# A change to a kernel

A Trainium2 kernel in raw Bass. Each change is traced through the code before it is run; then its result is given, and at the end why.

## The inputs

The reference program's inputs, by name, type and shape:

~~~text
x: float32 [16, 256, 512]
ctx_1024: float32 [16, 256, 256]
mask_BxS2_bf1: bool [16, 256]
L0_xattn_Wq: float32 [512, 2048]
L0_xattn_Wk: float32 [256, 1024]
L0_xattn_Wv: float32 [256, 1024]
L0_xattn_Wo: float32 [2048, 512]
L0_ffn_gate_w: float32 [32, 512]
L0_ffn_gate_bias: float32 [32]
L0_ffn_w1: float32 [32, 512, 256]
L0_ffn_w2: float32 [32, 256, 512]
L0_ffn_w3: float32 [32, 512, 256]
L0_ffn_shared_gate: float32 [512, 512]
L0_ffn_shared_up: float32 [512, 512]
L0_ffn_shared_down: float32 [512, 512]
~~~

## The kernel

This version passes the check below. Parts that the changes do not touch are left out, as marked.

~~~python
from collections import deque
from contextlib import ExitStack
import numpy as np
import concourse.bass as bass
import concourse.mybir as mybir
F32, F16, U32, U8 = mybir.dt.float32, mybir.dt.float16, mybir.dt.uint32, mybir.dt.uint8
ALU = mybir.AluOpType
ACT = mybir.ActivationFunctionType
AX = mybir.AxisListType
P = 128
B, T, D = 16, 256, 512
S, DC = 256, 256
HEADS, KV, HD = 16, 8, 128
PAIR = HEADS // KV
E, TOPK, GROUPS, TOPG = 32, 4, 4, 2
F, FS = 256, 512
ROUTE_SCALE = 2.0
CAP = 2 * (2 * 256 * TOPK // E)
N = B * T
EPG = E // GROUPS
TB, SB, KD, KC, FB, FSB = T // P, S // P, D // P, DC // P, F // P, FS // P
TURNS = B * KV
assert CAP == P
W_S = 64.0
X_S = 64.0
C_S = 16.0
V_S = 16.0
P_S = 1024.0
HS_S = 64.0
HE_S = 16.0
MASKED = 1e30
LN_EPS = 1e-5
SCORE_SCALE = 1.0 / float(np.sqrt(np.float32(HD)))
class Signal:
    def __init__(self, handle):
        self.handle, self.value = handle, 0
class Queue:
    def __init__(self):
        self.steps, self.seen = [], {}
    def wait(self, *marks):
        for mark in marks:
            if mark is None:
                continue
            signal, value = mark
            if self.seen.get(id(signal), 0) < value:
                self.seen[id(signal)] = value
                self.steps.append(lambda eng, h=signal.handle, v=value: eng.wait_ge(h, v))
    def do(self, build, signal=None, by=1):
        if signal is None:
            self.steps.append(build)
            return None
        self.steps.append(lambda eng, h=signal.handle: build(eng).then_inc(h, by))
        signal.value += by
        return (signal, signal.value)
    def run(self, eng):
        for step in self.steps:
            step(eng)
class Split:
    def __init__(self, hi, lo):
        self.hi, self.lo = hi, lo
    def __getitem__(self, at):
        return Split(self.hi[at], self.lo[at])
def build(nc, x, ctx_t, mask, mask_cols, wq, wk, wv, wo, gate_t, gate_bias, w1, w2, w3,
          shared_gate, shared_up, shared_down, out):
    stack = ExitStack()
    with stack:
        def sbuf(name, shape, dt=F32):
            return stack.enter_context(nc.sbuf_tensor(name, [P] + list(shape), dt))
        def split(name, shape):
            both = sbuf(name, [2] + list(shape), F16)
            if len(shape) == 1:
                return Split(both[:, 0, :], both[:, 1, :])
            return Split(both[:, 0], both[:, 1])
        def signal(name):
            return Signal(stack.enter_context(nc.semaphore(name)))
        xn2_rows = nc.dram_tensor("xn2_rows", (N + CAP, D), F32, kind="Internal").ap()
        slot_table = nc.dram_tensor("slot_table", (CAP * E, 2), U32, kind="Internal").ap()
# ... lines 78 to 88 left out
        sd_s = split("sd_s", [FSB, D])
        gate_s = split("gate_s", [KD, E])
        CHUNK = 2048
        weight_in = [sbuf(f"weight_in{n}", [CHUNK]) for n in range(2)]
        x_in = [sbuf(f"x_in{n}", [TB, D]) for n in range(2)]
        normed = sbuf("normed", [TB, D])
        xn_t = [split(f"xn_t{n}", [KD, T]) for n in range(2)]
        ctx_in = sbuf("ctx_in", [KC, S])
        ctx_s = [split(f"ctx_s{n}", [KC, S]) for n in range(2)]
        mask_in = sbuf("mask_in", [S], U8)
# ... lines 99 to 104 left out
        probs = sbuf("probs", [PAIR * TB, S])
# ... lines 106 to 109 left out
        p_rows = sbuf("p_rows", [2, PAIR * TB, S], F16)
        p_both = sbuf("p_both", [2, PAIR * TB, SB, P], F16)
# ... lines 112 to 116 left out
        rstd = sbuf("rstd", [TB])
        minus_half = sbuf("minus_half", [TB])
        x1 = sbuf("x1", [TB, D])
        xn2 = sbuf("xn2", [TB, D])
        xn2_t = split("xn2_t", [KD, T])
        tanh_g = sbuf("tanh_g", [T])
        gated = sbuf("gated", [T])
        hidden = sbuf("hidden", [T])
        h_t = split("h_t", [FSB, T])
# ... lines 126 to 137 left out
        chosen = sbuf("chosen", [TB, TOPK])
        expert_no = sbuf("expert_no", [E])
        one_hot = sbuf("one_hot", [TB, TOPK, E])
# ... lines 141 to 153 left out
        ident = sbuf("ident", [P])
        blank = sbuf("blank", [E, 2], U32)
        EW = KD * 2 * F + FB * D
        AHEAD = 3
# ... lines 158 to 167 left out
        def bank(name):
            return stack.enter_context(nc.psum_tensor(name, [P, 512], F32))
# ... lines 170 to 174 left out
        bank_free = {}
        use = [1]
        def filler_bank():
            return f"fill{use[0]}", ps_fill[use[0]]
        sync, pool, act, dve, pe = (Queue() for _ in range(5))
        consts = signal("consts")
        pe_query, pe_key, pe_score, pe_trans = (signal(n) for n in ("pe_query", "pe_key", "pe_score", "pe_trans"))
        pe_head, pe_out, pe_fill = signal("pe_head"), signal("pe_out"), signal("pe_fill")
# ... lines 183 to 192 left out
        out_rows, out_xn2 = signal("out_rows"), signal("out_xn2")
# ... lines 194 to 198 left out
        dve_low, turned = signal("dve_low"), signal("turned")
        out_blank = signal("out_blank")
        mark = {}
        def load(signal_, dst, src, *after):
            sync.wait(*after)
            return sync.do(lambda e: e.dma_start(dst, src), signal_, 16)
        def product(dst, a, b, first, last):
            pe.do(lambda e: e.matmul(dst, a.hi, b.hi, start=first, stop=False))
            pe.do(lambda e: e.matmul(dst, a.hi, b.lo, start=False, stop=False))
            final = lambda e: e.matmul(dst, a.lo, b.hi, start=False, stop=last)
            return final
        def products(dst, pairs, sig=None, first=True, last=True):
            for n, (a, b) in enumerate(pairs):
                final = product(dst, a, b, first and n == 0, last and n == len(pairs) - 1)
                end = n == len(pairs) - 1
                m = pe.do(final, sig if end else None)
            return m
        def split_psum(src, dst, scale, ready, vector_scale=None):
            s = scale if vector_scale is None else vector_scale
            act.wait(ready)
            hi = act.do(lambda e: e.activation(dst.hi, src, ACT.Copy, scale=s), act_hi)
            dve.wait(hi)
            return dve.do(lambda e: e.scalar_tensor_tensor(dst.lo, src, s, dst.hi, ALU.mult, ALU.subtract), dve_lo)
        def split_sbuf(src, dst, scale, ready, free=None, on_act=False):
            if on_act:
                act.wait(ready, free)
                hi = act.do(lambda e: e.activation(dst.hi, src, ACT.Copy, scale=scale), act_hi)
            else:
                pool.wait(ready, free)
                hi = pool.do(lambda e: e.tensor_scalar(dst.hi, src, scale, 1.0, ALU.mult, ALU.mult), pool_hi)
            dve.wait(ready, free, hi)
            return dve.do(lambda e: e.scalar_tensor_tensor(dst.lo, src, scale, dst.hi, ALU.mult, ALU.subtract), dve_lo)
        side = deque()
        def begin(name, pieces):
            side.append((name, pieces))
        def piece():
            if side and next(side[0][1], "end") == "end":
                side.popleft()
                piece()
        def finish(name):
            while any(n == name for n, _ in side):
                _, pieces = side.popleft()
                for _ in pieces:
                    pass
        def constants():
            pool.do(lambda e: e.memset(ident[:, :], 0.0), consts)
            pool.do(lambda e: e.memset(earlier[:, :], 1.0), consts)
            pool.do(lambda e: e.memset(lower[:, :, :], 1.0), consts)
            pool.do(lambda e: e.memset(xn2[:, 0, :], 0.0), consts)
            pool.do(lambda e: e.memset(blank[:, :, 1], 0), consts)
            m = pool.do(lambda e: e.memset(minus_half[:, :], -0.5), consts)
            pool.wait(m)
            pool.do(lambda e: e.affine_select(out=ident[:, :], in_=ident[:, :], compare_op=ALU.not_equal, fill=1.0,
                                              base=0, pattern=[[-1, P]], channel_multiplier=1), consts)
            pool.do(lambda e: e.affine_select(out=earlier[:, :], in_=earlier[:, :], compare_op=ALU.is_gt, fill=0.0,
                                              base=0, pattern=[[1, P]], channel_multiplier=-1), consts)
            pool.do(lambda e: e.affine_select(out=lower[:, :, :], in_=lower[:, :, :], compare_op=ALU.is_gt, fill=0.0,
                                              base=0, pattern=[[1, GROUPS], [-1, GROUPS]], channel_multiplier=0), consts)
            pool.do(lambda e: e.memset(ones[:, :], 1.0), consts)
            pool.do(lambda e: e.memset(taken[:, :], 0.0), consts)
            pool.do(lambda e: e.iota(expert_no[:, :], pattern=[[1, E]], base=0, channel_multiplier=0,
                                     allow_small_or_imprecise_dtypes=True), consts)
            m = pool.do(lambda e: e.iota(blank[:, :, 0], pattern=[[0, E]], base=N, channel_multiplier=1), consts)
            mark["consts"] = m
            for q in (pool, dve, pe, act):
                q.wait(m)
            act.do(lambda e: e.activation(prob_sum[:, 0:TB], minus_half[:, :], ACT.Exp), act_fn)
        def small_inputs():
            load(in_const, mask_cols_in[:, :], mask_cols)
            load(in_const, bias_row[:, :], gate_bias.broadcast_to([P, E]))
            dve.wait((in_const, in_const.value))
            m = dve.do(lambda e: e.tensor_scalar(value_scale[:, :], mask_cols_in[:, :], V_S / (W_S * C_S), None, ALU.mult),
                       dve_route)
            act.wait(m)
            dve.wait(m)
        def blank_rows():
            load(out_blank, slot_table.rearrange("(p e) c -> p (e c)", e=E), blank[:, :, :].rearrange("p e c -> p (e c)"),
                 mark["consts"])
            load(out_blank, xn2_rows[N:N + CAP, :], xn2[:, 0, :])
            load(out_blank, out[N:N + CAP, :], xn2[:, 0, :])
            mark["blank"] = (out_blank, out_blank.value)
        weight_jobs = []
        def weight_job(name, dst, src, rows, cols):
            weight_jobs.append((name, dst, src, rows, cols))
        def rows_of(w):
            return w.rearrange("(k p) n -> p k n", p=P)
        def plan_weights():
            weight_job("wk", wk_s, rows_of(wk), KC, KV * HD)
            weight_job(("wq", 0), wq_s[:, :, 0:512], rows_of(wq)[:, :, 0:512], KD, 512)
            weight_job("wv", wv_s, rows_of(wv), KC, KV * HD)
            for c in range(4):
                if c:
                    weight_job(("wq", c), wq_s[:, :, c * 512:(c + 1) * 512], rows_of(wq)[:, :, c * 512:(c + 1) * 512], KD, 512)
                weight_job(("wo", c), wo_s[:, 4 * c:4 * c + 4, :], rows_of(wo)[:, 4 * c:4 * c + 4, :], 4, D)
            weight_job("gate", gate_s, rows_of(gate_t), KD, E)
            weight_job("sg", sg_s, rows_of(shared_gate), KD, FS)
            weight_job("su", su_s, rows_of(shared_up), KD, FS)
            weight_job("sd", sd_s, rows_of(shared_down), FSB, D)
# ... lines 297 to 305 left out
        def prepare_weight():
            n = prepared[0]
            name, dst, src, rows, cols = weight_jobs[n]
            buf = weight_in[n % 2][:, 0:rows * cols].rearrange("p (k n) -> p k n", k=rows)
            prepared[0] += 1
            for k in range(rows):
                mark[name] = mark["weight_free", n % 2] = split_sbuf(buf[:, k], dst[:, k], W_S, mark["in", name], on_act=k % 2 == 0)
                if k < rows - 1:
                    yield
            load_weight()
            yield
        def load_x(b):
            mark["x", b] = load(in_x[b % 2], x_in[b % 2][:, :, :],
                                x[b * T:(b + 1) * T, :].rearrange("(t p) d -> p t d", p=P), mark.get(("x1", b - 2)))
        def load_ctx(b):
            mark["ctx_in", b] = load(in_ctx, ctx_in[:, :, :], ctx_t[:, b * S:(b + 1) * S].rearrange("(k p) s -> p k s", p=P),
                                     mark.get(("ctx", b - 1)))
        def prepare_ctx(b):
            mark["ctx", b] = split_sbuf(ctx_in[:, :, :], ctx_s[b % 2], C_S, mark["ctx_in", b],
                                        mark.get(("key_pe", (b - 1) * KV - 1)))
        def load_mask(b):
            mark["mask_in", b] = load(in_mask, mask_in[:, :], mask[b:b + 1, :].broadcast_to([P, S]),
                                      mark.get(("mask", b - 1)))
        def prepare_mask(b):
            pool.wait(mark["mask_in", b], mark.get(("max", (b - 1) * KV - 1)))
            mark["mask", b] = pool.do(lambda e: e.tensor_scalar(mask_add[b % 2][:, :], mask_in[:, :], -1.0, MASKED,
                                                                ALU.add, ALU.mult), pool_mask)
        def layer_norm(src, dst, ready, free):
            dve.wait(ready, mark.get("rstd"))
            for t in range(TB):
                m = dve.do(lambda e, t=t: e.bn_stats(stats[:, t, :], src[:, t, :]), dve_stats)
                if t < TB - 1:
                    yield
            dve.wait(m)
            for t in range(TB):
                m = dve.do(lambda e, t=t: e.bn_aggr(mean_var[:, t, :], stats[:, t, :]), dve_stats)
            pool.wait(m, mark.get("normed_last"))
            m = pool.do(lambda e: e.tensor_scalar(var_eps[:, :], mean_var[:, :, 1], LN_EPS, 1.0, ALU.add, ALU.mult), pool_rstd)
            pool.wait(m)
            m = mark["rstd"] = pool.do(lambda e: e.tensor_tensor(rstd[:, :], var_eps[:, :], minus_half[:, :], ALU.pow), pool_rstd)
            yield
            yield
            dve.wait(m, *free)
            for t in range(TB):
                mark["normed_last"] = dve.do(lambda e, t=t: e.tensor_scalar(
                    dst[:, t, :], src[:, t, :], mean_var[:, t, 0:1], rstd[:, t:t + 1], ALU.subtract, ALU.mult), dve_normed)
        def transpose_rows(src, dst, t, ready, free, scale):
            fill, ps = filler_bank()
            pe.wait(ready, bank_free.get(fill))
            for k in range(KD):
                m = pe.do(lambda e, k=k: e.transpose(ps[:, k * P:(k + 1) * P], src[:, t, k * P:(k + 1) * P], ident[:, :]),
                          pe_fill if k == KD - 1 else None)
            act.wait(*free)
            r = split_psum(ps[:, :].rearrange("p (k t) -> p k t", k=KD), dst[:, :, t * P:(t + 1) * P], scale, m)
            bank_free[fill] = r
            return r
        def query(i, h):
            b, g = divmod(i, KV)
            pe.wait(mark["xn_t", b], mark["wq", g // 2], bank_free.get("query"))
            n = (g * PAIR + h) * HD
            m = products(ps_query[:, h * T:(h + 1) * T],
                         [(wq_s[:, k, n:n + HD], xn_t[b % 2][:, k, :]) for k in range(KD)],
                         pe_query if h == PAIR - 1 else None)
            if h < PAIR - 1:
                return
            act.wait(mark.get(("score_pe", i - 1)))
            mark["query_pe", i] = m
            mark["query", i] = bank_free["query"] = split_psum(ps_query[:, :], q_t, 1.0 / (W_S * X_S), m)
        def key(i):
            b, g = divmod(i, KV)
            pe.wait(mark["ctx", b], mark["wk"], bank_free.get("fill0"))
            m = products(ps_fill[0][:, 0:S], [(wk_s[:, k, g * HD:(g + 1) * HD], ctx_s[b % 2][:, k, :]) for k in range(KC)], pe_key)
            mark["key_pe", i] = m
            act.wait(mark.get(("score_pe", i - 1)))
            mark["key", i] = bank_free["fill0"] = split_psum(ps_fill[0][:, 0:S], k_t, 1.0 / (W_S * C_S), m)
        def value(b, half, s):
            cols = slice(half * 512, (half + 1) * 512)
            fill, ps = filler_bank()
            pe.wait(mark["ctx", b], mark["wv"], bank_free.get(fill))
            m = products(ps[:, :], [(ctx_s[b % 2][:, k, s * P:(s + 1) * P], wv_s[:, k, cols]) for k in range(KC)], pe_fill)
            act.wait(mark.get(("head_pe", (b - 1) * KV - 1)))
            n = b * SB + s
            mark["value", b, half, s] = bank_free[fill] = split_psum(
                ps[:, :], v_s[b % 2][:, s, cols], None, m, vector_scale=value_scale[:, n:n + 1])
        def scores(i):
            pe.wait(mark["query", i], mark["key", i], bank_free.get("score"))
            for h in range(PAIR):
                for t in range(TB):
                    c = h * T + t * P
                    m = products(ps_score[h][:, t * S:(t + 1) * S], [(q_t[:, c:c + P], k_t)],
                                 pe_score if t == TB - 1 else None)
                mark["score_pe", i, h] = m
            mark["score_pe", i] = m
        def softmax_exp(i):
            b = i // KV
            dve.wait(mark["mask", b], mark.get(("low", i - 1)), mark.get(("norm", i - 1)))
            for c in range(PAIR * TB):
                h, t = divmod(c, TB)
                dve.wait(mark["score_pe", i, h])
                m = dve.do(lambda e, c=c, h=h, t=t: e.tensor_tensor_reduce(
                    out=probs[:, c, :], in0=ps_score[h][:, t * S:(t + 1) * S], in1=mask_add[b % 2][:, :],
                    scale=-SCORE_SCALE, scalar=3e38, op0=ALU.add, op1=ALU.min, accum_out=neg_max[:, c:c + 1]), dve_max)
                act.wait(m)
                a = act.do(lambda e, c=c: e.activation(probs[:, c, :], probs[:, c, :], ACT.Exp, bias=neg_max[:, c:c + 1],
                                                       scale=-1.0, accum_out=prob_sum[:, c:c + 1]), act_exp)
            mark["max", i] = bank_free["score"] = m
            mark["exp", i] = a
        def softmax_norm(i):
            dve.wait(mark["exp", i], mark.get(("norm", i - 1)))
            r = dve.do(lambda e: e.reciprocal(prob_inv[:, :], prob_sum[:, :]), dve_inv)
            dve.wait(r)
            r = dve.do(lambda e: e.tensor_scalar(prob_scale[:, :], prob_inv[:, :], P_S, None, ALU.mult), dve_inv)
            pool.wait(r, mark.get(("probs", i - 1)))
            for c in range(PAIR * TB):
                mark["norm", i, c] = pool.do(lambda e, c=c: e.tensor_scalar(
                    p_rows[:, 0, c, :], probs[:, c, :], prob_scale[:, c:c + 1], 1.0, ALU.mult, ALU.mult), pool_norm)
            mark["norm", i] = mark["norm", i, PAIR * TB - 1]
            dve.wait(r)
        def softmax_low(i, cs):
            for c in cs:
                dve.wait(mark["norm", i, c])
                mark["low", i] = dve.do(lambda e, c=c: e.scalar_tensor_tensor(
                    p_rows[:, 1, c, :], probs[:, c, :], prob_scale[:, c:c + 1], p_rows[:, 0, c, :], ALU.mult, ALU.subtract),
                    dve_low)
        def transpose_probs(i):
            sync.wait(mark["norm", i], mark["low", i], mark.get(("head_pe", i - 1)), mark.get(("probs", i - 1)))
            mark["probs", i] = sync.do(lambda e: e.dma_start_transpose(
                p_both[:, :, :, :, :].rearrange("p h c s t -> p (h c s) t"),
                p_rows[:, :, :, :].rearrange("p h c s -> p (h c s)")), turned, 16)
        def attend(i):
            b, g = divmod(i, KV)
            pe.wait(mark["probs", i], mark["value", b, g // 4, 0], mark["value", b, g // 4, 1], bank_free.get("head"))
            m = products(ps_head[:, :], [(v_s[b % 2][:, s, g * HD:(g + 1) * HD], p_t[s]) for s in range(SB)], pe_head)
            mark["head_pe", i] = m
            act.wait(mark.get(("out_pe", i - 1)))
            mark["head", i] = bank_free["head"] = split_psum(ps_head[:, :], o_t, 1.0 / P_S, m)
        def project(i):
            b, g = divmod(i, KV)
            pe.wait(mark["head", i], mark["wo", g // 2], bank_free.get("out") if g == 0 else None)
            for t in range(TB):
                m = products(ps_out[t][:, :], [(o_t[:, h * T + t * P:h * T + (t + 1) * P], wo_s[:, g * PAIR + h, :])
                                               for h in range(PAIR)],
                             pe_out if t == TB - 1 else None, first=g == 0, last=g == KV - 1)
            mark["out_pe", i] = m
        def residual(b):
            dve.wait(mark["out_pe", b * KV + KV - 1], mark["x", b], mark.get(("rows_out", b - 1)))
            for t in range(TB):
                m = dve.do(lambda e, t=t: e.scalar_tensor_tensor(x1[:, t, :], ps_out[t][:, :], 1.0 / (V_S * W_S),
                                                                 x_in[b % 2][:, t, :], ALU.mult, ALU.add), dve_residual)
                mark["x1", b] = bank_free["out"] = m
                yield
        def gate(b):
            fill, ps = filler_bank()
            pe.wait(mark["xn2_t", b], mark["gate"], bank_free.get(fill))
            for t in range(TB):
                m = products(ps[:, t * E:(t + 1) * E],
                             [(xn2_t[:, k, t * P:(t + 1) * P], gate_s[:, k, :]) for k in range(KD)],
                             pe_fill if t == TB - 1 else None)
            act.wait(m)
            m = act.do(lambda e: e.activation(exp_neg[:, :, :], ps[:, 0:TB * E].rearrange("p (t e) -> p t e", e=E),
                                              ACT.Exp, scale=-1.0 / (W_S * X_S)), act_fn)
            bank_free[fill] = mark["exp_neg", b] = m
        def chain(build_):
            m = dve.do(build_, dve_route)
            dve.wait(m)
            return m
# ... lines 472 to 516 left out
            def count_uses(e):
                with nc.allow_low_precision(reason="0 and 1 are exact in float16"):
                    return e.reduce_sum(uses[:, :, :], one_hot[:, :, :, :].rearrange("p t k e -> p t e k"), AX.X)
# ... lines 520 to 541 left out
        def rank(b):
            fill, ps = filler_bank()
            pe.wait(mark["uses", b], bank_free.get(fill))
            for t in range(TB):
                for u in range(t + 1):
                    pe.do(lambda e, t=t, u=u: e.matmul(ps[:, t * E:(t + 1) * E], (earlier if u == t else ones)[:, :],
                                                       uses[:, u, :], start=u == 0, stop=u == t))
            for u in range(TB):
                m = pe.do(lambda e, u=u: e.matmul(ps[:, TB * E:(TB + 1) * E], ones[:, :], uses[:, u, :], start=u == 0,
                                                  stop=u == TB - 1), pe_fill if u == TB - 1 else None)
            mark["rank_pe", b] = m
        def place(b):
            fill, ps = filler_bank()
            dve.wait(mark["rank_pe", b])
            chain(lambda e: e.tensor_tensor(position[:, :, :], ps[:, 0:TB * E].rearrange("p (t e) -> p t e", e=E),
                                            taken[:, :].unsqueeze(1).broadcast_to([P, TB, E]), ALU.add))
            bank_free[fill] = chain(lambda e: e.tensor_tensor(taken[:, :], ps[:, TB * E:(TB + 1) * E], taken[:, :], ALU.add))
        def find_slots(b):
            yield from pick(position, my_position)
            chain(lambda e: e.scalar_tensor_tensor(slot_f[:, :, :], my_position[:, :, :], float(E), chosen[:, :, :],
                                                   ALU.mult, ALU.add))
            mark["slot", b] = dve.do(lambda e: e.tensor_copy(slot_at[b % 2][:, :, :], slot_f[:, :, :]), dve_route)
            yield
        def record(b):
# ... lines 566 to 574 left out
            mark["scattered", b] = m
        def swiglu(g_psum, u_psum, dst, scale, ready, free):
            k = 1.0 / (W_S * X_S)
            act.wait(ready, mark.get("glu_last"))
            m = act.do(lambda e: e.activation(tanh_g[:, :], g_psum, ACT.Tanh, scale=0.5 * k), act_fn)
            dve.wait(m)
            m = dve.do(lambda e: e.scalar_tensor_tensor(gated[:, :], tanh_g[:, :], 1.0, g_psum, ALU.add, ALU.mult), dve_glu)
            dve.wait(m, *free)
            m = dve.do(lambda e: e.scalar_tensor_tensor(dst, gated[:, :], 0.5 * k * k * scale, u_psum, ALU.mult, ALU.mult), dve_glu)
            mark["glu_last"] = m
            return m
        def shared_up_part(b, f):
            fill, ps = filler_bank()
            pe.wait(mark["xn2_t", b], mark["sg"], mark["su"], bank_free.get(fill))
            for n, w in enumerate((sg_s, su_s)):
                m = products(ps[:, n * T:(n + 1) * T], [(w[:, k, f * P:(f + 1) * P], xn2_t[:, k, :]) for k in range(KD)],
                             pe_fill if n else None)
            mark["xn2_t_read", b] = m
            m = swiglu(ps[:, 0:T], ps[:, T:2 * T], hidden[:, :], HS_S, m, [mark.get("hidden_read")])
            bank_free[fill] = m
            pool.wait(m, mark.get(("shared_pe", b - 1)))
            m = pool.do(lambda e: e.tensor_scalar(h_t.hi[:, f, :], hidden[:, :], 1.0, 1.0, ALU.mult, ALU.mult), pool_hi)
            pool.wait(m)
            mark["hidden", b] = mark["hidden_read"] = pool.do(
                lambda e: e.tensor_tensor(h_t.lo[:, f, :], hidden[:, :], h_t.hi[:, f, :], ALU.subtract), pool_hi)
        def shared_down_part(b, t):
            fill, ps = filler_bank()
            pe.wait(mark["hidden", b], mark["sd"], bank_free.get(fill))
            m = products(ps[:, :], [(h_t[:, f, t * P:(t + 1) * P], sd_s[:, f, :]) for f in range(FSB)], pe_fill)
            mark["shared_pe", b] = m
            dve.wait(m, mark["x1", b])
            m = bank_free[fill] = dve.do(lambda e: e.scalar_tensor_tensor(
                x1[:, t, :], ps[:, :], 1.0 / (HS_S * W_S), x1[:, t, :], ALU.mult, ALU.add), dve_residual)
            r = b * T + t * P
            mark["rows_out", b] = load(out_rows, out[r:r + P, :], x1[:, t, :], m)
        def normalise_x(b):
            yield from layer_norm(x_in[b % 2], normed, mark["x", b], [mark.get(("xn_t", b - 1))])
            mark["normed", b] = mark["normed_last"]
            yield
        def x_t(b, t):
            mark["xn_t", b] = transpose_rows(normed, xn_t[b % 2], t, mark["normed", b],
                                             [mark.get(("query_pe", (b - 1) * KV - 1))], X_S)
        def normalise_x1(b):
            yield from layer_norm(x1, xn2, mark["x1", b],
                                  [mark.get(("xn2_out", b - 1)), mark.get(("xn2_t", b - 1)), mark["blank"]])
            m = mark["xn2", b] = mark["normed_last"]
            mark["xn2_out", b] = load(out_xn2, xn2_rows[b * T:(b + 1) * T, :].rearrange("(t p) d -> p t d", p=P),
                                      xn2[:, :, :], m)
            yield
        def xn2_transposed(b, t):
            mark["xn2_t", b] = transpose_rows(xn2, xn2_t, t, mark["xn2", b], [mark.get(("xn2_t_read", b - 1))], X_S)
        def fillers(b, j):
            ahead, behind = b + 1 < B, 0 <= b - 1
            a, z = b + 1, b - 1
            none = lambda: None
            table_ = {
                0: [ahead and (lambda: value(a, 0, 0)), ahead and (lambda: value(a, 0, 1))],
                1: [ahead and (lambda: value(a, 1, 0)), ahead and (lambda: value(a, 1, 1))],
                2: [behind and (lambda: xn2_transposed(z, 0)), behind and (lambda: xn2_transposed(z, 1))],
                3: [behind and (lambda: gate(z)), behind and (lambda: shared_up_part(z, 0))],
                4: [ahead and (lambda: x_t(a, 0)), behind and (lambda: shared_up_part(z, 1))],
                5: [ahead and (lambda: x_t(a, 1)), behind and (lambda: shared_up_part(z, 2))],
                6: [behind and (lambda: (rank(z), place(z))), behind and (lambda: shared_up_part(z, 3))],
                7: [behind and (lambda: shared_down_part(z, 0)), behind and (lambda: shared_down_part(z, 1))],
            }
            return [f or none for f in table_[j]]
        def begin_side_work(b, j):
            ahead, behind = b + 1 < B, 0 <= b - 1
            if j == 1:
                finish("residual")
                if behind:
                    begin("x1 normed", normalise_x1(b - 1))
                if ahead:
                    load_x(b + 1)
                    load_mask(b + 1)
            if j == 2 and ahead:
                prepare_mask(b + 1)
                begin("x normed", normalise_x(b + 1))
            if j == 4 and b + 2 < B:
                load_ctx(b + 2)
        before_fillers = {2: "x1 normed", 4: "x normed", 6: "chosen"}
        def prologue():
            plan_weights()
            load_x(0)
            load_ctx(0)
            load_weight()
            load_weight()
            load_mask(0)
            constants()
            begin("x", normalise_x(0))
            finish("x")
            for t in range(TB):
                use[0] = t
                x_t(0, t)
            prepare_ctx(0)
            begin("wk", prepare_weight())
            finish("wk")
            key(0)
            begin("wq", prepare_weight())
            finish("wq")
            for h in range(PAIR):
                query(0, h)
            prepare_mask(0)
            small_inputs()
            blank_rows()
            load_ctx(1)
        prepare_at = {0: 2, 2: 2, 4: 2, 6: 2, 7: 1, 8: 1, 9: 1}
        def attention():
            for i in range(TURNS + 1):
# ... lines 684 to 690 left out
                    scores(i)
                    softmax_exp(i)
                if i == 0:
                    for half in range(2):
                        for s in range(SB):
                            use[0] = 1 - s
                            value(0, half, s)
                    prepare_ctx(1)
                if i + 1 < TURNS:
                    key(i + 1)
# ... lines 701 to 703 left out
                    softmax_norm(i)
                if j in before_fillers:
                    finish(before_fillers[j])
                first, second = fillers(b, j) if i < TURNS else (lambda: None,) * 2
                use[0] = 1
                first()
                if i < TURNS and b and j == 3:
# ... lines 711 to 730 left out
                piece()
                if prepare_at.get(i, 0):
                    finish("weight")
                if i < TURNS and j == 7:
                    if b:
                        finish("slots")
                        record(b - 1)
# ... lines 738 to 747 left out
        def load_expert(e_):
            up, down = expert_views(e_)
            after = [mark.get(("expert_split", e_ - AHEAD)), mark["query_pe", TURNS - 1], mark["key_pe", TURNS - 1]]
            sig = in_expert[e_ % AHEAD]
            load(sig, up[:, :, 0:F], w1[e_].rearrange("(p k) n -> p k n", p=P), *after)
            load(sig, up[:, :, F:2 * F], w3[e_].rearrange("(p k) n -> p k n", p=P))
            mark["expert_in", e_] = load(sig, down, w2[e_].rearrange("(p k) n -> p k n", p=P))
        def prepare_expert(e_, part):
            src, dst = expert_in[e_ % AHEAD], expert_w[e_ % AHEAD]
            third = EW // 3
            at = slice(part * third, (part + 1) * third)
            free = [mark.get(("expert_y_pe", e_ - AHEAD)), mark["out_pe", TURNS - 1]]
            if part < 2:
                act.wait(mark["expert_in", e_], *free)
                m = act.do(lambda e: e.activation(dst.hi[:, at], src[:, at], ACT.Copy, scale=W_S), act_hi)
            else:
                pool.wait(mark["expert_in", e_], *free)
                m = pool.do(lambda e: e.tensor_scalar(dst.hi[:, at], src[:, at], W_S, 1.0, ALU.mult, ALU.mult), pool_hi)
            dve.wait(mark["expert_in", e_], m, *free)
            mark["expert_split", e_] = dve.do(lambda e: e.scalar_tensor_tensor(
                dst.lo[:, at], src[:, at], W_S, dst.hi[:, at], ALU.mult, ALU.subtract), dve_lo)
        def load_table():
# ... lines 770 to 773 left out
            mark["slot_weight"] = dve.do(lambda e: e.tensor_scalar(slot_weight[:, :], table[:, :, 1].bitcast(F32),
                                                                   1.0 / (HE_S * W_S), None, ALU.mult), dve_route)
            act.wait(mark["slot_weight"])
        def gather(e_):
            pool.wait(mark.get(("rows_pe", e_ - 3)), mark["xn2_out", B - 1], mark["x1", B - 1], mark["x1", B - 2])
            mark["gathered", e_] = pool.do(lambda e: e.indirect_dma_start(
                rows_in[e_ % 3], None, xn2_rows, bass.IndirectOffsetOnAxis(ap=table[:, e_, 0:1], axis=0),
                bounds_check=N + CAP - 1, oob_is_err=True), gathered[e_ % 3], 16)
        def expert_rows(e_):
            rows = rows_in[e_ % 3].rearrange("c (p k) -> c k p", k=KD)
            ps = ps_fill[e_ % 2]
            pe.wait(mark["gathered", e_], bank_free.get(f"fill{e_ % 2}"))
            for k in range(KD):
                m = pe.do(lambda e, k=k: e.transpose(ps[:, k * P:(k + 1) * P], rows[:, k, :], ident[:, :]),
                          pe_fill if k == KD - 1 else None)
            mark["rows_pe", e_] = m
            act.wait(mark.get(("expert_up_pe", e_ - 2)), mark["query_pe", TURNS - 1])
            mark["rows_t", e_] = bank_free[f"fill{e_ % 2}"] = split_psum(
                ps[:, :].rearrange("p (k c) -> p k c", k=KD), rows_t[e_ % 2][:, :, 0:P], X_S, m)
        def expert_up(e_):
            ps = ps_score[e_ % 2]
            w = expert_w[e_ % AHEAD][:, 0:KD * 2 * F]
            pe.wait(mark["rows_t", e_], mark["expert_split", e_], bank_free.get(f"up{e_ % 2}"), bank_free.get("score"))
            m = products(ps[:, :], [(rows_t[e_ % 2][:, k, 0:P], w[:, k * 2 * F:(k + 1) * 2 * F]) for k in range(KD)], pe_score)
            mark["expert_up_pe", e_] = m
# ... lines 799 to 811 left out
        def expert_down(e_):
            ps = ps_out[e_ % 2]
            w = expert_w[e_ % AHEAD][:, KD * 2 * F:]
            pe.wait(mark["expert_ht", e_], bank_free.get(f"y{e_ % 2}"), bank_free.get("out"))
            m = products(ps[:, :], [(expert_h_t[e_ % 2][:, f, :], w[:, f * D:(f + 1) * D]) for f in range(FB)], pe_out)
            mark["expert_y_pe", e_] = m
            act.wait(m, mark.get(("added", e_ - 4)), mark["sd"])
            m = bank_free[f"y{e_ % 2}"] = act.do(lambda e: e.activation(
                expert_y[e_ % 4], ps[:, :], ACT.Copy, scale=slot_weight[:, e_:e_ + 1]), act_y)
            pool.wait(m, mark.get(("added", e_ - 1)), mark["rows_out", B - 1])
            mark["added", e_] = pool.do(lambda e: e.indirect_dma_start(
                out, bass.IndirectOffsetOnAxis(ap=table[:, e_, 0:1], axis=0), expert_y[e_ % 4], None,
                bounds_check=N + CAP - 1, oob_is_err=True, compute_op=ALU.add), added, 16)
        def tail():
            z = B - 1
            for e_ in range(AHEAD):
                load_expert(e_)
            finish("residual")
            begin("x1 normed", normalise_x1(z))
            finish("x1 normed")
            for t in range(TB):
                use[0] = 1 - t
                xn2_transposed(z, t)
            gate(z)
            begin("chosen", choose(z))
            finish("chosen")
            shared_up_part(z, 0)
            rank(z)
            place(z)
            begin("slots", find_slots(z))
            finish("slots")
            record(z)
            load_table()
            for e_ in range(3):
                gather(e_)
            for f in range(1, FSB):
                use[0] = f % 2
                shared_up_part(z, f)
            for e_ in range(2):
                for part in range(3):
                    prepare_expert(e_, part)
                load_expert(e_ + AHEAD)
            for t in range(TB):
                shared_down_part(z, t)
        def experts():
            for e_ in range(2):
                expert_rows(e_)
                gather(e_ + 3)
            for e_ in range(E + 1):
                if e_ < E:
                    expert_up(e_)
                if e_ >= 1:
                    expert_down(e_ - 1)
                if e_ + 2 < E:
                    prepare_expert(e_ + 2, 0)
                if e_ < E:
                    expert_hidden(e_)
                if e_ + 2 < E:
                    prepare_expert(e_ + 2, 1)
                    prepare_expert(e_ + 2, 2)
                    expert_rows(e_ + 2)
                    if e_ + 5 < E:
                        gather(e_ + 5)
                    if e_ + 2 + AHEAD < E:
                        load_expert(e_ + 2 + AHEAD)
            pool.wait(mark["added", E - 1])
            sync.wait(mark["rows_out", B - 1], mark["xn2_out", B - 1], mark["blank"])
        prologue()
        attention()
        tail()
# ... lines 882 to 888 left out
def kernel(x, ctx_1024, mask_BxS2_bf1, L0_xattn_Wq, L0_xattn_Wk, L0_xattn_Wv, L0_xattn_Wo, L0_ffn_gate_w, L0_ffn_gate_bias,
# ... lines 890 to 906 left out
    args = [nc.dram_tensor(k, a.shape, mybir.dt.from_np(a.dtype), kind="ExternalInput").ap() for k, a in arrays.items()]
    out = nc.dram_tensor("out_rows_dram", (N + CAP, D), F32, kind="ExternalOutput").ap()
# ... lines 909 to 912 left out
~~~

## The check

Each version is built for the chip and then run in the instruction-level simulator with its race detector on. The run must end, and the outputs must be finite and agree with the reference within bounds. A version can fail by a data race, a semaphore race, a deadlock, NaN or inf, wrong values, a read of memory that it has not written, or a refusal by the build. The simulator fills memory that was never written with NaN and refuses most reads of bytes that still belong to an earlier tile.

## Change 1, to the kernel above

~~~diff
--- before.py
+++ after.py
@@ -92,7 +92,11 @@
         weight_in = [sbuf(f"weight_in{n}", [CHUNK]) for n in range(2)]
         x_in = [sbuf(f"x_in{n}", [TB, D]) for n in range(2)]
         normed = sbuf("normed", [TB, D])
-        xn_t = [split(f"xn_t{n}", [KD, T]) for n in range(2)]
+        rows_split = sbuf("rows_split", [2, KD, TB, P], F16)
+        xn_both = [sbuf(f"xn_both{n}", [2, KD, T], F16) for n in range(2)]
+        xn2_both = sbuf("xn2_both", [2, KD, T], F16)
+        xn_t = [Split(both[:, 0, :, :], both[:, 1, :, :]) for both in xn_both]
+        xn2_t = Split(xn2_both[:, 0, :, :], xn2_both[:, 1, :, :])
         ctx_in = sbuf("ctx_in", [KC, S])
         ctx_s = [split(f"ctx_s{n}", [KC, S]) for n in range(2)]
         mask_in = sbuf("mask_in", [S], U8)
@@ -117,8 +121,6 @@
         rstd = sbuf("rstd", [TB])
         minus_half = sbuf("minus_half", [TB])
         x1 = sbuf("x1", [TB, D])
-        xn2 = sbuf("xn2", [TB, D])
-        xn2_t = split("xn2_t", [KD, T])
         tanh_g = sbuf("tanh_g", [T])
         gated = sbuf("gated", [T])
         hidden = sbuf("hidden", [T])
@@ -244,7 +246,7 @@
             pool.do(lambda e: e.memset(ident[:, :], 0.0), consts)
             pool.do(lambda e: e.memset(earlier[:, :], 1.0), consts)
             pool.do(lambda e: e.memset(lower[:, :, :], 1.0), consts)
-            pool.do(lambda e: e.memset(xn2[:, 0, :], 0.0), consts)
+            pool.do(lambda e: e.memset(x1[:, 0, :], 0.0), consts)
             pool.do(lambda e: e.memset(blank[:, :, 1], 0), consts)
             m = pool.do(lambda e: e.memset(minus_half[:, :], -0.5), consts)
             pool.wait(m)
@@ -274,8 +276,8 @@
         def blank_rows():
             load(out_blank, slot_table.rearrange("(p e) c -> p (e c)", e=E), blank[:, :, :].rearrange("p e c -> p (e c)"),
                  mark["consts"])
-            load(out_blank, xn2_rows[N:N + CAP, :], xn2[:, 0, :])
-            load(out_blank, out[N:N + CAP, :], xn2[:, 0, :])
+            load(out_blank, xn2_rows[N:N + CAP, :], x1[:, 0, :])
+            load(out_blank, out[N:N + CAP, :], x1[:, 0, :])
             mark["blank"] = (out_blank, out_blank.value)
         weight_jobs = []
         def weight_job(name, dst, src, rows, cols):
@@ -349,16 +351,21 @@
             for t in range(TB):
                 mark["normed_last"] = dve.do(lambda e, t=t: e.tensor_scalar(
                     dst[:, t, :], src[:, t, :], mean_var[:, t, 0:1], rstd[:, t:t + 1], ALU.subtract, ALU.mult), dve_normed)
-        def transpose_rows(src, dst, t, ready, free, scale):
-            fill, ps = filler_bank()
-            pe.wait(ready, bank_free.get(fill))
-            for k in range(KD):
-                m = pe.do(lambda e, k=k: e.transpose(ps[:, k * P:(k + 1) * P], src[:, t, k * P:(k + 1) * P], ident[:, :]),
-                          pe_fill if k == KD - 1 else None)
-            act.wait(*free)
-            r = split_psum(ps[:, :].rearrange("p (k t) -> p k t", k=KD), dst[:, :, t * P:(t + 1) * P], scale, m)
-            bank_free[fill] = r
-            return r
+        def split_rows(src, ready):
+            for t in range(TB):
+                at = [rows_split[:, h, :, t, :] for h in range(2)]
+                m = split_sbuf(src[:, t, :].rearrange("p (k d) -> p k d", k=KD), Split(*at), X_S, ready, mark.get("rows_turned"))
+                mark["rows_split"] = mark["normed_split"] = m
+                yield
+        def turn(dst, src, *after):
+            sync.wait(mark.get("turned"), *after)
+            m = mark["turned"] = sync.do(lambda e: e.dma_start_transpose(dst, src), turned, 16)
+            return m
+        def turn_rows(both, *free):
+            m = mark["rows_turned"] = turn(both[:, :, :, :].rearrange("p h k (t q) -> p (h k t) q", q=P),
+                                           rows_split[:, :, :, :, :].rearrange("p h k t d -> p (h k t d)"),
+                                           mark["rows_split"], *free)
+            return m
         def query(i, h):
             b, g = divmod(i, KV)
             pe.wait(mark["xn_t", b], mark["wq", g // 2], bank_free.get("query"))
@@ -428,10 +435,9 @@
                     p_rows[:, 1, c, :], probs[:, c, :], prob_scale[:, c:c + 1], p_rows[:, 0, c, :], ALU.mult, ALU.subtract),
                     dve_low)
         def transpose_probs(i):
-            sync.wait(mark["norm", i], mark["low", i], mark.get(("head_pe", i - 1)), mark.get(("probs", i - 1)))
-            mark["probs", i] = sync.do(lambda e: e.dma_start_transpose(
-                p_both[:, :, :, :, :].rearrange("p h c s t -> p (h c s) t"),
-                p_rows[:, :, :, :].rearrange("p h c s -> p (h c s)")), turned, 16)
+            mark["probs", i] = turn(p_both[:, :, :, :, :].rearrange("p h c s t -> p (h c s) t"),
+                                    p_rows[:, :, :, :].rearrange("p h c s -> p (h c s)"),
+                                    mark["norm", i], mark["low", i], mark.get(("head_pe", i - 1)))
         def attend(i):
             b, g = divmod(i, KV)
             pe.wait(mark["probs", i], mark["value", b, g // 4, 0], mark["value", b, g // 4, 1], bank_free.get("head"))
@@ -448,7 +454,7 @@
                              pe_out if t == TB - 1 else None, first=g == 0, last=g == KV - 1)
             mark["out_pe", i] = m
         def residual(b):
-            dve.wait(mark["out_pe", b * KV + KV - 1], mark["x", b], mark.get(("rows_out", b - 1)))
+            dve.wait(mark["out_pe", b * KV + KV - 1], mark["x", b], mark.get(("rows_out", b - 1)), mark["blank"])
             for t in range(TB):
                 m = dve.do(lambda e, t=t: e.scalar_tensor_tensor(x1[:, t, :], ps_out[t][:, :], 1.0 / (V_S * W_S),
                                                                  x_in[b % 2][:, t, :], ALU.mult, ALU.add), dve_residual)
@@ -589,6 +595,8 @@
             for n, w in enumerate((sg_s, su_s)):
                 m = products(ps[:, n * T:(n + 1) * T], [(w[:, k, f * P:(f + 1) * P], xn2_t[:, k, :]) for k in range(KD)],
                              pe_fill if n else None)
+                if n == 0:
+                    yield
             mark["xn2_t_read", b] = m
             m = swiglu(ps[:, 0:T], ps[:, T:2 * T], hidden[:, :], HS_S, m, [mark.get("hidden_read")])
             bank_free[fill] = m
@@ -600,7 +608,10 @@
         def shared_down_part(b, t):
             fill, ps = filler_bank()
             pe.wait(mark["hidden", b], mark["sd"], bank_free.get(fill))
-            m = products(ps[:, :], [(h_t[:, f, t * P:(t + 1) * P], sd_s[:, f, :]) for f in range(FSB)], pe_fill)
+            pairs = [(h_t[:, f, t * P:(t + 1) * P], sd_s[:, f, :]) for f in range(FSB)]
+            products(ps[:, :], pairs[:FSB // 2], last=False)
+            yield
+            m = products(ps[:, :], pairs[FSB // 2:], pe_fill, first=False)
             mark["shared_pe", b] = m
             dve.wait(m, mark["x1", b])
             m = bank_free[fill] = dve.do(lambda e: e.scalar_tensor_tensor(
@@ -608,36 +619,44 @@
             r = b * T + t * P
             mark["rows_out", b] = load(out_rows, out[r:r + P, :], x1[:, t, :], m)
         def normalise_x(b):
-            yield from layer_norm(x_in[b % 2], normed, mark["x", b], [mark.get(("xn_t", b - 1))])
-            mark["normed", b] = mark["normed_last"]
-            yield
-        def x_t(b, t):
-            mark["xn_t", b] = transpose_rows(normed, xn_t[b % 2], t, mark["normed", b],
-                                             [mark.get(("query_pe", (b - 1) * KV - 1))], X_S)
+            yield from layer_norm(x_in[b % 2], normed, mark["x", b], [mark.get("normed_split"), mark.get("xn2_out")])
+            yield
+            yield from split_rows(normed, mark["normed_last"])
+        def turn_x(b):
+            mark["xn_t", b] = turn_rows(xn_both[b % 2], mark.get(("query_pe", (b - 1) * KV - 1)))
         def normalise_x1(b):
-            yield from layer_norm(x1, xn2, mark["x1", b],
-                                  [mark.get(("xn2_out", b - 1)), mark.get(("xn2_t", b - 1)), mark["blank"]])
-            m = mark["xn2", b] = mark["normed_last"]
-            mark["xn2_out", b] = load(out_xn2, xn2_rows[b * T:(b + 1) * T, :].rearrange("(t p) d -> p t d", p=P),
-                                      xn2[:, :, :], m)
-            yield
-        def xn2_transposed(b, t):
-            mark["xn2_t", b] = transpose_rows(xn2, xn2_t, t, mark["xn2", b], [mark.get(("xn2_t_read", b - 1))], X_S)
+            yield from layer_norm(x1, normed, mark["x1", b],
+                                  [mark.get("normed_split"), mark.get("xn2_out")])
+            m = mark["normed_last"]
+            mark["xn2_out"] = load(out_xn2, xn2_rows[b * T:(b + 1) * T, :].rearrange("(t p) d -> p t d", p=P),
+                                      normed[:, :, :], m)
+            yield
+            yield from split_rows(normed, m)
+        def turn_x1(b):
+            mark["xn2_t", b] = turn_rows(xn2_both, mark.get(("xn2_t_read", b - 1)))
         def fillers(b, j):
-            ahead, behind = b + 1 < B, 0 <= b - 1
+            nothing = lambda: None
+            if b == 0:
+                tiles = [(b_, half, s_) for b_ in (0, 1) for half in range(2) for s_ in range(SB)][SB:]
+                return nothing, ((lambda: value(*tiles[j - 1])) if 1 <= j <= len(tiles) else nothing)
             a, z = b + 1, b - 1
-            none = lambda: None
-            table_ = {
-                0: [ahead and (lambda: value(a, 0, 0)), ahead and (lambda: value(a, 0, 1))],
-                1: [ahead and (lambda: value(a, 1, 0)), ahead and (lambda: value(a, 1, 1))],
-                2: [behind and (lambda: xn2_transposed(z, 0)), behind and (lambda: xn2_transposed(z, 1))],
-                3: [behind and (lambda: gate(z)), behind and (lambda: shared_up_part(z, 0))],
-                4: [ahead and (lambda: x_t(a, 0)), behind and (lambda: shared_up_part(z, 1))],
-                5: [ahead and (lambda: x_t(a, 1)), behind and (lambda: shared_up_part(z, 2))],
-                6: [behind and (lambda: (rank(z), place(z))), behind and (lambda: shared_up_part(z, 3))],
-                7: [behind and (lambda: shared_down_part(z, 0)), behind and (lambda: shared_down_part(z, 1))],
-            }
-            return [f or none for f in table_[j]]
+            ahead, behind = a < B, z < B
+            values = {1: 0, 2: 1}
+            if j == 0:
+                return halves(shared_down_part(z - 1, 1)) if z else (nothing, nothing)
+            if j in values:
+                return tuple((lambda s=s: value(a, values[j], s)) if ahead else nothing for s in range(SB))
+            if j in (4, 5):
+                return halves(shared_up_part(z, j - 3))
+            if j == 7:
+                return halves(shared_down_part(z, 0))
+            return {3: (lambda: gate(z), lambda: whole(shared_up_part(z, 0))),
+                    6: (lambda: (rank(z), place(z)), lambda: whole(shared_up_part(z, 3)))}[j]
+        def halves(steps):
+            return lambda: next(steps), lambda: whole(steps)
+        def whole(steps):
+            for _ in steps:
+                pass
         def begin_side_work(b, j):
             ahead, behind = b + 1 < B, 0 <= b - 1
             if j == 1:
@@ -647,12 +666,12 @@
                 if ahead:
                     load_x(b + 1)
                     load_mask(b + 1)
-            if j == 2 and ahead:
+            if j == 3 and ahead:
                 prepare_mask(b + 1)
                 begin("x normed", normalise_x(b + 1))
             if j == 4 and b + 2 < B:
                 load_ctx(b + 2)
-        before_fillers = {2: "x1 normed", 4: "x normed", 6: "chosen"}
+        before_fillers = {6: "chosen"}
         def prologue():
             plan_weights()
             load_x(0)
@@ -663,9 +682,7 @@
             constants()
             begin("x", normalise_x(0))
             finish("x")
-            for t in range(TB):
-                use[0] = t
-                x_t(0, t)
+            turn_x(0)
             prepare_ctx(0)
             begin("wk", prepare_weight())
             finish("wk")
@@ -691,10 +708,9 @@
                     scores(i)
                     softmax_exp(i)
                 if i == 0:
-                    for half in range(2):
-                        for s in range(SB):
-                            use[0] = 1 - s
-                            value(0, half, s)
+                    for s in range(SB):
+                        use[0] = 1 - s
+                        value(0, 0, s)
                     prepare_ctx(1)
                 if i + 1 < TURNS:
                     key(i + 1)
@@ -704,7 +720,7 @@
                     softmax_norm(i)
                 if j in before_fillers:
                     finish(before_fillers[j])
-                first, second = fillers(b, j) if i < TURNS else (lambda: None,) * 2
+                first, second = fillers(b, j)
                 use[0] = 1
                 first()
                 if i < TURNS and b and j == 3:
@@ -731,6 +747,12 @@
                 piece()
                 if prepare_at.get(i, 0):
                     finish("weight")
+                if i < TURNS and b and j == 2:
+                    finish("x1 normed")
+                    turn_x1(b - 1)
+                if i < TURNS and b + 1 < B and j == 5:
+                    finish("x normed")
+                    turn_x(b + 1)
                 if i < TURNS and j == 7:
                     if b:
                         finish("slots")
@@ -775,7 +797,7 @@
                                                                    1.0 / (HE_S * W_S), None, ALU.mult), dve_route)
             act.wait(mark["slot_weight"])
         def gather(e_):
-            pool.wait(mark.get(("rows_pe", e_ - 3)), mark["xn2_out", B - 1], mark["x1", B - 1], mark["x1", B - 2])
+            pool.wait(mark.get(("rows_pe", e_ - 3)), mark["xn2_out"], mark["x1", B - 1], mark["x1", B - 2])
             mark["gathered", e_] = pool.do(lambda e: e.indirect_dma_start(
                 rows_in[e_ % 3], None, xn2_rows, bass.IndirectOffsetOnAxis(ap=table[:, e_, 0:1], axis=0),
                 bounds_check=N + CAP - 1, oob_is_err=True), gathered[e_ % 3], 16)
@@ -829,13 +851,14 @@
             finish("residual")
             begin("x1 normed", normalise_x1(z))
             finish("x1 normed")
-            for t in range(TB):
-                use[0] = 1 - t
-                xn2_transposed(z, t)
+            turn_x1(z)
+            use[0] = 1
             gate(z)
             begin("chosen", choose(z))
             finish("chosen")
-            shared_up_part(z, 0)
+            use[0] = 0
+            whole(shared_up_part(z, 0))
+            use[0] = 1
             rank(z)
             place(z)
             begin("slots", find_slots(z))
@@ -846,13 +869,14 @@
                 gather(e_)
             for f in range(1, FSB):
                 use[0] = f % 2
-                shared_up_part(z, f)
+                whole(shared_up_part(z, f))
             for e_ in range(2):
                 for part in range(3):
                     prepare_expert(e_, part)
                 load_expert(e_ + AHEAD)
             for t in range(TB):
-                shared_down_part(z, t)
+                use[0] = t
+                whole(shared_down_part(z, t))
         def experts():
             for e_ in range(2):
                 expert_rows(e_)
@@ -875,7 +899,7 @@
                     if e_ + 2 + AHEAD < E:
                         load_expert(e_ + 2 + AHEAD)
             pool.wait(mark["added", E - 1])
-            sync.wait(mark["rows_out", B - 1], mark["xn2_out", B - 1], mark["blank"])
+            sync.wait(mark["rows_out", B - 1], mark["xn2_out"], mark["blank"])
         prologue()
         attention()
         tail()
~~~

### Trace

1. Hunks in order.
   - `rows_split` [2,4,2,128] F16 is added. `xn_both[0..1]` and `xn2_both` [2,4,256] F16 are wrapped as `xn_t` and `xn2_t`.
   - `xn2` and the old `xn2_t` go.
   - `constants` and `blank_rows` use `x1[:, 0, :]` as the zero source.
   - `transpose_rows` (PE, fill bank, ACT, DVE) becomes `split_rows` (Pool, DVE) plus `turn_rows` (sync DMA transpose on `turned`).
   - `transpose_probs` goes through `turn`.
   - `residual` also waits on `mark["blank"]`.
   - `shared_up_part` and `shared_down_part` become generators.
   - `normalise_x` and `normalise_x1` both write `normed`, and the `xn2_out` key loses its index.
   - `fillers`, `begin_side_work`, `before_fillers`, the prologue, attention, tail, `gather` and the final wait follow.

2. Space. `xn2` was 2·512·4 = 4096 bytes per partition, and `rows_split` is 2·4·2·128·2 = 4096. The `xn_t` and `xn2_t` bytes are unchanged at 4096 each. The net change is zero.

3. Does the transpose give the right layout? The source is `"p h k t d -> p (h k t d)"`, so column block c=(h,k,t) holds token row q in partition q and feature d in the column. The destination is `"p h k (t q) -> p (h k t) q"`, with strides 1024, 256, 128 and 1. These fold, since k = 2·128 and h = 4·256. Block c then puts feature d of token t·128+q at partition d, offset h·1024+k·256+t·128+q. That is `xn_t[:, k, t*P+q]`. There are 16 blocks, as in `p_both` (2·4·2). The Trainium skill's DMA page asks for a 2-byte type, an SBUF destination, HWDGE and a partition count that is a multiple of 16; F16, SBUF, sync and 128 satisfy this.

4. Can two transposes be in flight? `turn` begins with `sync.wait(mark.get("turned"), *after)`, and every transpose goes through it. Each waits for the full previous multiple of 16. The DMA page warns about two transposing streams and about two DMAs sharing one semaphore; full serialisation on one queue meets both warnings.

5. `rows_split` hazards. Pool writes hi after `pool.wait(ready, free)` with free = `rows_turned`. DVE writes lo after `ready, free, hi`. `turn_rows` waits on `mark["rows_split"]`, the t=1 lo. DVE waited for Pool's t=1 hi, so all four parts are ordered before the DMA. The reverse direction needs each turn emitted before the next split. The order is turn_x(0) in the prologue, x(1) started at b=0 j=3 and turned at j=5, x1(0) started at b=1 j=1 and turned at j=2, then x(2) at j=3. The alternation holds through b=14; b=15 has only the x1 turn, then the tail's.

6. `normed` is now shared. Could `free` be stale, since the list is formed at the generator's first `next`? `side` is first in, first out, and "x1 normed" is finished at j=2 before "x normed" begins at j=3, which is finished at j=5. The prior `normed_split` is therefore the t=1 mark, and `xn2_out` is set. The readers of what the norms write to `normed` are Pool hi, DVE lo (which waited for hi) and the store. `dve.wait(m, *free)` covers them all.

7. `out_xn2`: store b+1 waits on `normed_last`, whose DVE waited for the previous `xn2_out`. No two stores share the semaphore in flight. `gather` and the final sync wait read the unindexed mark after `normalise_x1(15)`, so they see its last value.

8. Zero rows. Pool memsets `x1[:, 0, :]` under `consts`. Sync waits on `mark["consts"]` before the blank loads. `residual(0)` is the first other writer, and it waits on `mark["blank"]` = 48. The gather's read of rows N.. was ordered through `normalise_x1`'s blank wait; now it is ordered through `mark["x1", B-1]`, whose DVE waited on blank. That closes it.

9. Overwrite of the transposed tiles. `turn_x(b+1)` waits on `query_pe` b·8−1, the last query of batch b−1, which used the same parity. The first query of b+1 is needed after j=5. `turn_x1(z)` waits on `xn2_t_read` of z−1, set at f=3 in j=6. `gate(z)`, an earlier reader, is before it on PE, and the Trainium skill's TensorE page states that matmuls start and end in order.

10. Split generators and PSUM. At j=4, 5, 7 and 0, `first` takes fill1 and `second` resumes with the same local `ps`. Between them `key` writes only `ps_fill[0]`, and printed attention work uses the query, score, head and out banks. In `shared_down_part`, pairs 0–1 run with start on the first and `last=False`; pairs 2–3 run with `first=False`. Nothing printed starts a group in fill1 between, so under the PSUM page's `has_written` rule the sum continues. In `shared_up_part` the g group is complete before u's start clears the bank's bits.

11. Coverage of `fillers`.
    - b=0: six tiles at j=1..6: (0,1,0), (0,1,1), (1,0,0) to (1,1,1). `value(0,0,s)` is done at i=0. `attend(4)` needs half 1, emitted by i=2. `prepare_ctx(1)` is at i=0, before j=3.
    - b=7: values of batch 8 at j=1, 2; gate 6 at j=3; up parts 0–3 at j=3..6; down (6,0) at j=7; down (6,1) at b=8, j=0.
    - i=128: b=16, j=0, z=15 gives down (14,1). The guard on `fillers` was removed for this. Batch 15 is done in the tail.
    No part is lost, given that `second()` is called at i=128; that call is in the left-out lines of attention.

12. Context buffer: `ctx_s[0]` is read by `value(0,1,1)` at i=2. `prepare_ctx(2)` waits on `key_pe` 7, which is emitted at i=6, later on PE.

13. Is down (z−1,1) at j=0 ahead of `residual(z)`? `residual` fetches `mark.get(("rows_out", b - 1))` at its first piece. If a piece ran before `second()`, it would see only the t=0 store, and DVE would overwrite `x1[:, 1]` too early. The residual needs `mark["out_pe", ...]` from `project(i-1)` in the same turn. The position of that begin and of `second()` is left out. The printed `piece()` comes before `finish("residual")` at j=1. No printed line puts the residual first, so this remains a risk rather than a finding.

14. `h_t`: up part 0 of z at j=3 waits on `shared_pe` of z−1, updated by down (z−1,1) at j=0. The order is right.

15. Mask and x: `load_x` and `load_mask` are at j=1, and `prepare_mask` and `normalise_x` now at j=3, so their marks exist. The mask is first used at the next j=0.

16. Deadlock. All steps are appended in one program order and every wait names a mark already made. Each queue is in order, so no cycle can form. New keys `xn2_out` and `rows_turned` use `mark.get` before first definition; the plain reads come later.

17. Tail. `turn_x1(15)`, then gate on fill1, up 0 on fill0, rank and place on fill1, up 1..3 on f%2, down on t; each waits on `bank_free`. The expert phase takes `bank_free` as well. The shape of `rows_t` comes from left-out carving, but `xn_t` keeps [4,256] halves with the same strides as `split` gave.

18. Values: the same scale 64 and the same hi/lo split, now before an exact 2-byte transpose. `scalar_tensor_tensor` reads both SBUF inputs from partition 0.

19. Weighing. Every printed hazard closes. The riskiest new access is the deferred update of `x1[:, 1]` at j=0 against `residual`, closed by `mark.get(("rows_out", b - 1))` provided the residual is begun after `second()`. The next is the shared `normed`, closed by `[mark.get("normed_split"), mark.get("xn2_out")]`. The forecast is a pass, with the unseen order in attention as the remaining doubt.

Verdict before the run: it passes the check (chance of passing: 80 in 100).

### Result

The version passed the check.

## Why change 1 passed

A near version was refused by the build:

~~~text
AssertionError: ran out of SBUF while allocating tensor one_hot (dt.float32[128, 2, 4, 32]); need 1024B, have 864B (base=228480, top=229344)
  line 934, in kernel: build(nc, *args, out)
  line 143, in build: one_hot = sbuf("one_hot", [TB, TOPK, E])
  line 68, in sbuf: return stack.enter_context(nc.sbuf_tensor(name, [P] + list(shape), dt))
~~~

From that version to this one (the hunks that bear on the fault; 2 others are left out):

~~~diff
--- before.py
+++ after.py
@@ -122,5 +122,4 @@
         minus_half = sbuf("minus_half", [TB])
         x1 = sbuf("x1", [TB, D])
-        xn2 = sbuf("xn2", [TB, D])
         tanh_g = sbuf("tanh_g", [T])
         gated = sbuf("gated", [T])
@@ -248,5 +247,5 @@
             pool.do(lambda e: e.memset(earlier[:, :], 1.0), consts)
             pool.do(lambda e: e.memset(lower[:, :, :], 1.0), consts)
-            pool.do(lambda e: e.memset(xn2[:, 0, :], 0.0), consts)
+            pool.do(lambda e: e.memset(x1[:, 0, :], 0.0), consts)
             pool.do(lambda e: e.memset(blank[:, :, 1], 0), consts)
             m = pool.do(lambda e: e.memset(minus_half[:, :], -0.5), consts)
@@ -278,6 +277,6 @@
             load(out_blank, slot_table.rearrange("(p e) c -> p (e c)", e=E), blank[:, :, :].rearrange("p e c -> p (e c)"),
                  mark["consts"])
-            load(out_blank, xn2_rows[N:N + CAP, :], xn2[:, 0, :])
-            load(out_blank, out[N:N + CAP, :], xn2[:, 0, :])
+            load(out_blank, xn2_rows[N:N + CAP, :], x1[:, 0, :])
+            load(out_blank, out[N:N + CAP, :], x1[:, 0, :])
             mark["blank"] = (out_blank, out_blank.value)
         weight_jobs = []
@@ -353,9 +352,9 @@
                 mark["normed_last"] = dve.do(lambda e, t=t: e.tensor_scalar(
                     dst[:, t, :], src[:, t, :], mean_var[:, t, 0:1], rstd[:, t:t + 1], ALU.subtract, ALU.mult), dve_normed)
-        def split_rows(src, ready, last):
+        def split_rows(src, ready):
             for t in range(TB):
                 at = [rows_split[:, h, :, t, :] for h in range(2)]
                 m = split_sbuf(src[:, t, :].rearrange("p (k d) -> p k d", k=KD), Split(*at), X_S, ready, mark.get("rows_turned"))
-                mark["rows_split"] = mark[last] = m
+                mark["rows_split"] = mark["normed_split"] = m
                 yield
         def turn(dst, src, *after):
@@ -456,5 +455,5 @@
             mark["out_pe", i] = m
         def residual(b):
-            dve.wait(mark["out_pe", b * KV + KV - 1], mark["x", b], mark.get(("rows_out", b - 1)))
+            dve.wait(mark["out_pe", b * KV + KV - 1], mark["x", b], mark.get(("rows_out", b - 1)), mark["blank"])
             for t in range(TB):
                 m = dve.do(lambda e, t=t: e.scalar_tensor_tensor(x1[:, t, :], ps_out[t][:, :], 1.0 / (V_S * W_S),
@@ -621,17 +620,17 @@
             mark["rows_out", b] = load(out_rows, out[r:r + P, :], x1[:, t, :], m)
         def normalise_x(b):
-            yield from layer_norm(x_in[b % 2], normed, mark["x", b], [mark.get(("xn_rows", b - 1))])
-            yield
-            yield from split_rows(normed, mark["normed_last"], ("xn_rows", b))
+            yield from layer_norm(x_in[b % 2], normed, mark["x", b], [mark.get("normed_split"), mark.get("xn2_out")])
+            yield
+            yield from split_rows(normed, mark["normed_last"])
         def turn_x(b):
             mark["xn_t", b] = turn_rows(xn_both[b % 2], mark.get(("query_pe", (b - 1) * KV - 1)))
         def normalise_x1(b):
-            yield from layer_norm(x1, xn2, mark["x1", b],
-                                  [mark.get(("xn2_out", b - 1)), mark.get(("xn2_rows", b - 1)), mark["blank"]])
+            yield from layer_norm(x1, normed, mark["x1", b],
+                                  [mark.get("normed_split"), mark.get("xn2_out")])
             m = mark["normed_last"]
-            mark["xn2_out", b] = load(out_xn2, xn2_rows[b * T:(b + 1) * T, :].rearrange("(t p) d -> p t d", p=P),
-                                      xn2[:, :, :], m)
-            yield
-            yield from split_rows(xn2, m, ("xn2_rows", b))
+            mark["xn2_out"] = load(out_xn2, xn2_rows[b * T:(b + 1) * T, :].rearrange("(t p) d -> p t d", p=P),
+                                      normed[:, :, :], m)
+            yield
+            yield from split_rows(normed, m)
         def turn_x1(b):
             mark["xn2_t", b] = turn_rows(xn2_both, mark.get(("xn2_t_read", b - 1)))
~~~

The tightest place is SBUF space. The change adds `rows_split`, 2·4·2·128·2 = 4096 bytes per partition, and removes `xn2`, 2·512·4 = 4096 bytes, so the total stays that of the passing kernel. The near version held both and was refused at `one_hot`: "need 1024B, have 864B". Without the 4096 bytes, that point would have 864 + 4096 = 4960 bytes, leaving 3936 after `one_hot` for the tensors that follow. The rule is the allocator's, from the message.

Dropping `xn2` moves its two jobs, and each needs an order. `normed` now serves both norms. `[mark.get("normed_split"), mark.get("xn2_out")]` makes DVE wait for the last split and for the store. The name `normed_split` is written by either split, so it covers whichever norm came before. The zero rows come from `x1[:, 0, :]`, and `residual` waits on `mark["blank"]` (3 loads, 48) before it overwrites them. These orderings come from the code. Versions without them were not run.

The trace in hindsight. The forecast was right. Step 2 decided it: its 4096 against 4096 is the swap that the near version lacked; steps 6 to 8 closed the reuse that follows. Step 9 is false in "`gate(z)`, an earlier reader, is before it on PE": `turn_x1(z)` runs at j=2 and `gate(z)` at j=3, so the earlier reader is `gate(z-1)`, and the conclusion stands. Step 10 is wrong to put `key` between `first` and `second`: `key(i + 1)` is printed before `first()` in the turn. This does no harm, since `key` writes only `ps_fill[0]`. Step 19 names the `x1[:, 1]` update as riskiest and leaves out space. Steps 10, 11 and 13 rest partly on left-out lines of attention. The result shows that the order doubted in step 13 holds in the simulator; it settles nothing about the chip.

To carry over. When a change adds an SBUF buffer to a nearly full kernel, add up what it frees in bytes. Then, for each buffer made to do a removed one's job, check that the next writer waits for every reader of both uses.
